# Start-up and tail rework of a fused graph-attention block: transposing the second group of x on the vector engine, and re-dividing the last normalisations between engines

A Trainium2 kernel in raw Bass, reviewed for correctness before it was run.

## The reference

~~~python
import numpy as np
import jax
import jax.numpy as jnp
def _softmax(x, axis=-1):
    return jax.nn.softmax(x, axis=axis)
def _gelu(x):
    return jax.nn.gelu(x, approximate=True)
def _silu(x):
    return jax.nn.silu(x)
def _sigmoid(x):
    return jax.nn.sigmoid(x)
def _layernorm(x, axis=-1, eps=1e-05):
    m = jnp.mean(x, axis=axis, keepdims=True)
    v = jnp.var(x, axis=axis, keepdims=True)
    return (x - m) / jnp.sqrt(v + eps)
def _scatter_add(tgt, idx, src, axis=0):
    return tgt.at[idx].add(src)
def _segment_sum(src, seg, n):
    return jax.ops.segment_sum(src, seg, n)
kernel_name = 'mk_adj_resnorm_d1_adj_r2_d5b27e'
def setup_inputs(seed: int=0):
    np.random.seed(seed)
    _w = jnp.asarray
    def _rec_inputs():
        import jax
        import jax.numpy as jnp
        _gk = jax.random.key(seed)
        x = -0.0001538 + 1 * jax.random.normal(jax.random.fold_in(_gk, 1), (128, 128, 384), jnp.float32)
        _a = jax.random.bernoulli(jax.random.fold_in(_gk, 2), 0.03125, (128, 128, 128))
        _a = jnp.logical_or(_a, jnp.eye(128, dtype=bool))
        adj = _a
        return (x, adj)
    x, adj = _rec_inputs()
    def _L0_gnn_setup():
        import jax, jax.numpy as jnp
        import numpy as np
        B, S, H = (4, 1024, 384)
        NUM_HEADS = 6
        HEAD_SIZE = H // NUM_HEADS
        NEG = -9000000000000000.0
        def _heads(x):
            b, s, _ = x.shape
            return x.reshape(b, s, NUM_HEADS, HEAD_SIZE).transpose(0, 2, 1, 3)
        key = jax.random.key(seed)
        ks = jax.random.split(key, 10)
        seq_inputs = jax.random.normal(ks[0], (B, S, H), dtype=jnp.float32)
        gm = jax.random.randint(ks[1], (B, S, S), 0, 2) > 0
        graph_mask = gm | jnp.eye(S, dtype=bool)[None]
        sc = 1.0 / np.sqrt(H)
        Wq = jax.random.normal(ks[2], (H, H), dtype=jnp.float32) * sc
        bq = jnp.zeros((H,), dtype=jnp.float32)
        Wk = jax.random.normal(ks[3], (H, H), dtype=jnp.float32) * sc
        bk = jnp.zeros((H,), dtype=jnp.float32)
        Wv = jax.random.normal(ks[4], (H, H), dtype=jnp.float32) * sc
        bv = jnp.zeros((H,), dtype=jnp.float32)
        Wf = jax.random.normal(ks[5], (H, H), dtype=jnp.float32) * sc
        bf = jnp.zeros((H,), dtype=jnp.float32)
        return {'seq_inputs': seq_inputs, 'Wq': Wq, 'bq': bq, 'Wk': Wk, 'bk': bk, 'Wv': Wv, 'bv': bv, 'Wf': Wf, 'bf': bf, 'graph_mask': graph_mask}
    _L0_gnn_all = _L0_gnn_setup()
    _L0_gnn_in = {k: v for k, v in _L0_gnn_all.items() if k in ('Wq', 'bq', 'Wk', 'bk', 'Wv', 'bv', 'Wf', 'bf')}
    del _L0_gnn_all
    return {'x': x, 'adj': adj, 'L0_gnn_Wq': _L0_gnn_in['Wq'], 'L0_gnn_bq': _L0_gnn_in['bq'], 'L0_gnn_Wk': _L0_gnn_in['Wk'], 'L0_gnn_bk': _L0_gnn_in['bk'], 'L0_gnn_Wv': _L0_gnn_in['Wv'], 'L0_gnn_bv': _L0_gnn_in['bv'], 'L0_gnn_Wf': _L0_gnn_in['Wf'], 'L0_gnn_bf': _L0_gnn_in['bf']}
def reference(x, adj, L0_gnn_Wq, L0_gnn_bq, L0_gnn_Wk, L0_gnn_bk, L0_gnn_Wv, L0_gnn_bv, L0_gnn_Wf, L0_gnn_bf):
    import jax
    import jax.numpy as jnp
    def _L0_gnn_ref(seq_inputs, Wq, bq, Wk, bk, Wv, bv, Wf, bf, graph_mask):
        import jax, jax.numpy as jnp
        import numpy as np
        B, S, H = (4, 1024, 384)
        NUM_HEADS = 6
        HEAD_SIZE = H // NUM_HEADS
        NEG = -9000000000000000.0
        def _heads(x):
            b, s, _ = x.shape
            return x.reshape(b, s, NUM_HEADS, HEAD_SIZE).transpose(0, 2, 1, 3)
        q = _heads(seq_inputs @ Wq + bq)
        k = _heads(seq_inputs @ Wk + bk)
        v = _heads(seq_inputs @ Wv + bv)
        scores = jnp.einsum('bhqd,bhkd->bhqk', q, k) / np.sqrt(HEAD_SIZE)
        bias = jnp.where(graph_mask, 0.0, NEG)[:, None]
        probs = jax.nn.softmax(scores + bias, axis=-1)
        ctx = jnp.einsum('bhqk,bhkd->bhqd', probs, v)
        ctx = ctx.transpose(0, 2, 1, 3).reshape(seq_inputs.shape[0], seq_inputs.shape[1], H)
        return ctx @ Wf + bf
    x = _layernorm(x + _L0_gnn_ref(x, L0_gnn_Wq, L0_gnn_bq, L0_gnn_Wk, L0_gnn_bk, L0_gnn_Wv, L0_gnn_bv, L0_gnn_Wf, L0_gnn_bf, adj), axis=-1)
    return x
_drawn_inputs = setup_inputs
def setup_inputs(seed=0):
    import zlib
    import numpy as np
    out = dict(_drawn_inputs(seed))
    spreads = {'L0_gnn_bq': (0.0, 0.1),
     'L0_gnn_bk': (0.0, 0.1),
     'L0_gnn_bv': (0.0, 0.1),
     'L0_gnn_bf': (0.0, 0.1)}
    factors = {}
    for name, (base, spread) in spreads.items():
        noise = np.random.default_rng([zlib.crc32(name.encode()), seed]).standard_normal(out[name].shape)
        drawn = base * np.exp(spread * noise) if base else spread * noise
        out[name] = jnp.asarray(drawn.astype(out[name].dtype))
    for name, factor in factors.items():
        out[name] = (out[name] * factor).astype(out[name].dtype)
    return out
~~~

## The kernel before

This version passed the check below.

Parts that the change does not touch are left out, as marked.

~~~python
from contextlib import ExitStack
import concourse.bass as bass
from concourse import mybir
ALU = mybir.AluOpType
ACT = mybir.ActivationFunctionType
AX = mybir.AxisListType
F32 = mybir.dt.float32
F32R = mybir.dt.float32r
U8 = mybir.dt.uint8
P = 128
BATCH = 128
SEQ = 128
HID = 384
HEADS = 6
HEAD = HID // HEADS
KC = HID // P
MATS = HEADS // 2
GROUP = 4
GTOK = GROUP * SEQ
GROUPS = BATCH // GROUP
LAST = GROUPS - 1
TURN = 2
BANK = 512
BLK = 32
BLOCKS = SEQ // BLK
MASKED = -9000000000000000.0
LOWEST = -3.0e38
SCALE = 1.0 / HEAD ** 0.5
EPS = 1e-5
RING = TURN * GROUP
BY_MATMUL = TURN * GROUP
BY_VECTOR = tuple(range(BATCH - 5, BATCH))
TURNED_HERE = (BATCH - 2, BATCH - 1)
TURNS = GROUPS // TURN - 1
QK_JOBS = [("q", 0), ("k", 0), ("q", 1), ("k", 1), ("k", 2), ("q", 2)]
CTX_BANKS = (0, 3, 1, 4)
NJ = len(QK_JOBS)
HALF = NJ // 2
WARM_UPS = (10, 4)
DMA = 16
def real(g, count=GROUPS):
    return not isinstance(g, int) or 0 <= g < count
def past(eng, sem, n, per=1):
    value = (n + 1) * per
    if isinstance(value, int) and value <= 0:
        return
    eng.wait_ge(sem, value)
def run_steps(eng, step, first=0, turns=TURNS):
# ... lines 49 to 55 left out
def attention_block(nc, x, adj, wq, bq, wk, bk, wv, bv, wf, bf, out):
    ctx = ExitStack()
    with ctx:
        def sb(name, shape, dt=F32):
            return ctx.enter_context(nc.sbuf_tensor(name, shape, dt))
        def sem(name):
            return ctx.enter_context(nc.semaphore(name))
        x_in = sb("x_in", [P, RING, HID])
        x_bias = sb("x_bias", [P, RING, HID])
        x_blocks = sb("x_blocks", [P, TURN, KC, GROUP * BLOCKS, BLK])
        xT = sb("xT", [P, GROUP, KC, SEQ])
        xT_hi = sb("xT_hi", [P, TURN, KC, GTOK], F32R)
        xT_lo = sb("xT_lo", [P, TURN, KC, GTOK], F32R)
        w_hi = {m: sb(f"w{m}_hi", [P, KC, HID], F32R) for m in "qkvf"}
        w_lo = {m: sb(f"w{m}_lo", [P, KC, HID], F32R) for m in "qkvf"}
        qT = sb("qT", [P, TURN, MATS, GTOK])
        kT = sb("kT", [P, TURN, MATS, GTOK])
        v_sb = sb("v_sb", [P, RING, HID])
        adj_u8 = sb("adj_u8", [P, TURN, GROUP, SEQ], U8)
        mask_bias = sb("mask_bias", [P, GROUP, SEQ])
# ... lines 76 to 79 left out
        inv_sum = sb("inv_sum", [P, GROUP, HEADS])
        p_turned = sb("p_turned", [P, 2, BLOCKS, HEADS, BLK])
        pT = sb("pT", [P, GROUP, BLOCKS, HEADS, BLK])
        p_out = nc.dram_tensor("p_out", (RING, P, HEADS * SEQ), F32).ap()
        cT_hi = sb("cT_hi", [P, GROUP, KC, SEQ], F32R)
        cT_lo = sb("cT_lo", [P, GROUP, KC, SEQ], F32R)
        y_sb = sb("y_sb", [P, GROUP, HID])
        w_raw = {"q": y_sb[:, 0:KC, :]}
        for m, later in (("v", probs[:, 0:2, :, :].rearrange("p e h k -> p (e h k)")),
                         ("k", probs[:, 2:4, :, :].rearrange("p e h k -> p (e h k)")),
                         ("f", pT[:, :, :, :, :].rearrange("p n a h j -> p (n a h j)"))):
            w_raw[m] = later[:, 0:KC * HID].rearrange("p (c n) -> p c n", n=HID)
        stats = sb("stats", [P, GROUP, 6])
        mean_var = sb("mean_var", [P, 3 * GROUP, 2])
        var_eps = sb("var_eps", [P, 3 * GROUP, 1])
        rstd = sb("rstd", [P, 3 * GROUP, 1])
        minus_half = sb("minus_half", [P, 1])
        ident = sb("ident", [P, P])
        bq_col = sb("bq_col", [P, KC])
        bk_col = sb("bk_col", [P, KC])
        bv_col = sb("bv_col", [P, KC])
        ones = sb("ones", [P, P])
        bv_rows = sb("bv_rows", [P, KC, HID])
        bf_row = sb("bf_row", [P, HID])
        bias_row = sb("bias_row", [P, HID])
        def ps(name, banks):
            return ctx.enter_context(nc.psum_tensor(name, [P, banks * BANK], F32))
        scores_ps = ps("scores_ps", 6)
        work_ps = [ps("work_ps0", 1), ps("work_ps1", 1)]
        def apart(eng):
            eng.nop(nofuse=True)
        def score_cols(e, h):
            tile = e * MATS + h // 2
            first = (h % 2 * MATS + tile // 4) * BANK + tile % 4 * SEQ
            return slice(first, first + SEQ)
        def ctx_bank(e):
            bank = CTX_BANKS[e]
            return scores_ps[:, bank * BANK:(bank + 1) * BANK]
        bias_bank = scores_ps[:, 5 * BANK:5 * BANK + HID]
        def stats_slot(e, n):
            late = n // GROUP - LAST + 2 if isinstance(n, int) else 0
            return max(late, 0) * GROUP + e
        def y_slot(e, n):
            if isinstance(n, int) and n >= LAST * GROUP:
                return qT[:, 0, :, :].rearrange("p m t -> p (m t)")[:, e * HID:(e + 1) * HID]
            if isinstance(n, int) and n >= (LAST - 1) * GROUP:
                return xT[:, e, :, :].rearrange("p k s -> p (k s)")
            return y_sb[:, e, :]
        def turned_bank(e, half):
            return work_ps[half] if e == GROUP - 1 else scores_ps[:, (2 + half * MATS) * BANK:(3 + half * MATS) * BANK]
        def tokens(e):
            return slice(e * SEQ, (e + 1) * SEQ)
        def chunks(ap):
            return ap[:, 0:HID].rearrange("p (c s) -> p c s", c=KC)
        def by_matmul(n):
            return isinstance(n, int) and n < BY_MATMUL
        def xT_bank(e):
            return scores_ps[:, e * BANK:(e + 1) * BANK]
        def xT_source(e, n):
            return chunks(xT_bank(e)) if by_matmul(n) else xT[:, e, :, :]
        x_loaded = [sem(f"x_loaded{n}") for n in range(RING)]
        x_blocks_loaded = [sem(f"x_blocks_loaded{n}") for n in range(TURN)]
        adj_loaded = [sem(f"adj_loaded{n}") for n in range(TURN)]
        y_stored = [sem(f"y_stored{n}") for n in range(GROUP)]
        p_stored = [sem(f"p_stored{n}") for n in range(2)]
        pT_landed = [sem(f"pT_landed{n}") for n in range(GROUP)]
        wf_loaded = sem("wf_loaded")
        w_part_loaded = {m: [sem(f"w{m}_loaded{k}") for k in range(KC)] for m in "qkv"}
        qk_biases_loaded = sem("qk_biases_loaded")
        vf_biases_loaded = sem("vf_biases_loaded")
# ... lines 150 to 171 left out
        sum_inverted = sem("sum_inverted")
        y_added = sem("y_added")
        y_stats = sem("y_stats")
        y_aggr = sem("y_aggr")
        var_ready = sem("var_ready")
        cT_hi_ready = sem("cT_hi_ready")
        xT_hi_ready = sem("xT_hi_ready")
        exp_done = sem("exp_done")
        v_copied = sem("v_copied")
        qk_copied = sem("qk_copied")
        masked_ready = sem("masked_ready")
        x_biased = sem("x_biased")
        probs_ready = sem("probs_ready")
        rstd_ready = sem("rstd_ready")
        y_ready = sem("y_ready")
        last_y_ready = sem("last_y_ready")
        def first_of(i, c):
            return (TURN * i + c) * GROUP
        def load_weight_rows(eng, m, w, k):
            eng.dma_start(w_raw[m][:, k, :], w[k * P:(k + 1) * P, :]).then_inc(w_part_loaded[m][k], DMA)
        def load_weight_part(eng, m, w, k):
            cols = slice(k * P, (k + 1) * P)
            eng.dma_start(w_raw[m][:, :, cols], w[:, cols].rearrange("(c p) n -> p c n", p=P)
                          ).then_inc(w_part_loaded[m][k], DMA)
        def part(m, k):
            return (slice(k, k + 1), slice(0, HID)) if m == "v" else (slice(0, KC), slice(k * P, (k + 1) * P))
        def load_bias_column(eng, dst, b, loaded):
            eng.dma_start(dst[:, :], b.rearrange("(c p) -> p c", p=P), allow_slow_non_contiguous=True
                          ).then_inc(loaded, DMA)
        block = ctx.enter_context(nc.Block())
        @block.sync
        def _(sp):
            def load_x(n, slot):
                past(sp, x_biased, n - RING)
                if isinstance(n, int):
                    past(sp, xT_done, min(n - RING, BY_MATMUL - 1))
                sp.dma_start(x_in[:, slot, :], x[bass.ds(n, 1), :, :].rearrange("b p d -> p (b d)")
                             ).then_inc(x_loaded[slot], DMA)
            def load_x_blocks(i, c, moves):
                g, slot = TURN * i + c, c % TURN
                if moves[0] == 0:
                    past(sp, x_turned, (g - 2) * GROUP + GROUP - 1 - BY_MATMUL)
                rows = x[bass.ds(g * GROUP, GROUP), :, :].rearrange("n (a j) d -> j (n a) d", j=BLK)
                for m in moves:
                    k, b = m // BLOCKS, m % BLOCKS
                    first = k * P + b * BLK
                    sp.dma_start(x_blocks[b * BLK:(b + 1) * BLK, slot, k, :, :],
                                 rows[:, :, first:first + BLK]).then_inc(x_blocks_loaded[slot], DMA)
            def load_adj(i, c):
                g, slot = TURN * i + c, c % TURN
                past(sp, masked_ready, (g - 2) * GROUP + GROUP - 1)
                sp.dma_start(adj_u8[:, slot, :, :],
                             adj[bass.ds(g * 2 * (GROUP // 2), GROUP), :, :].rearrange("b q k -> q b k")
                             ).then_inc(adj_loaded[slot], DMA)
            def store_blocks(c, e, n):
                past(sp, blocks_turned, n)
                sp.dma_start(p_out[c * GROUP + e], p_turned[:, e % 2, :, :, :].rearrange("p b h j -> p (b h j)")
                             ).then_inc(p_stored[e % 2], DMA)
            def load_blocks(i, c, e, n):
                past(sp, p_stored[e % 2], 2 * (TURN * i + c) + e // 2, per=DMA)
                past(sp, ctx_done, n - GROUP)
                for b in range(BLOCKS):
                    sp.dma_start(pT[b * BLK:(b + 1) * BLK, e, :, :, :].rearrange("i a h j -> i a (h j)"),
                                 p_out[c * GROUP + e].rearrange("(a i) (b f) -> b i a f", a=BLOCKS, b=BLOCKS)[b]
                                 ).then_inc(pT_landed[e], DMA)
            def store_y(e, n):
                if isinstance(n, int) and n in BY_VECTOR:
                    sp.wait_ge(last_y_ready, BY_VECTOR.index(n) + 1)
                else:
                    past(sp, y_ready, n)
                sp.dma_start(out[bass.ds(n, 1), :, :].rearrange("b p d -> p (b d)"), y_slot(e, n)
                             ).then_inc(y_stored[e], DMA)
            def step(i, c):
                g, n = TURN * i + c, first_of(i, c)
                if real(g + 3) and not by_matmul(n + 3 * GROUP):
                    load_x_blocks(i, c + 3, range(0, 4))
                if real(g - 2):
                    for e in (2, 3):
                        store_y(e, n - 2 * GROUP + e)
                if real(g + 2):
                    load_adj(i, c + 2)
                if real(g + 1) and not by_matmul(n + GROUP):
                    for e in range(GROUP):
                        load_x(n + GROUP + e, (c + 1) % TURN * GROUP + e)
                if real(g):
                    store_blocks(c, 0, n)
                if real(g + 3) and not by_matmul(n + 3 * GROUP):
                    load_x_blocks(i, c + 3, range(4, 8))
                if real(g):
                    load_blocks(i, c, 0, n)
                    store_blocks(c, 1, n + 1)
                if real(g + 3) and not by_matmul(n + 3 * GROUP):
                    load_x_blocks(i, c + 3, range(8, 12))
                if real(g):
                    load_blocks(i, c, 1, n + 1)
                    for e in (2, 3):
                        store_blocks(c, e, n + e)
                        load_blocks(i, c, e, n + e)
                if real(g - 1):
                    for e in (0, 1):
                        store_y(e, n - GROUP + e)
            def beginning():
                load_x(0, 0)
                load_weight_rows(sp, "v", wv, 1)
                for n in range(1, GROUP):
                    load_x(n, n)
                load_weight_part(sp, "k", wk, 0)
                load_bias_column(sp, bq_col, bq, qk_biases_loaded)
                load_bias_column(sp, bk_col, bk, qk_biases_loaded)
                load_weight_part(sp, "k", wk, 1)
                load_weight_part(sp, "q", wq, 2)
                for n in range(GROUP, BY_MATMUL):
                    load_x(n, n)
                load_bias_column(sp, bv_col, bv, vf_biases_loaded)
                sp.dma_start(bf_row[:, :], bf.rearrange("(a n) -> a n", a=1).broadcast_to([P, HID])
                             ).then_inc(vf_biases_loaded, DMA)
                sp.dma_start(w_raw["f"][:, :, :], wf.rearrange("(c p) n -> p c n", p=P)).then_inc(wf_loaded, DMA)
            def ending():
                n = LAST * GROUP
                store_y(2, n - 2 * GROUP + 2)
                for e in (0, 1):
                    store_blocks(LAST % TURN, e, n + e)
                    load_blocks(LAST // TURN, LAST % TURN, e, n + e)
                store_y(3, n - 2 * GROUP + 3)
                for e in range(GROUP):
                    store_y(e, n - GROUP + e)
                for e in range(GROUP):
                    store_y(e, n + e)
            beginning()
            run_steps(sp, step, -2, TURNS - 1)
            ending()
            for slot in range(GROUP):
                sp.wait_ge(y_stored[slot], DMA * GROUPS)
        @block.tensor
        def _(pe):
            def split_product(dst, pairs, done, n_chunks=KC):
                for k in range(n_chunks):
                    s_hi, s_lo, m_hi, m_lo = pairs(k)
# ... lines 310 to 313 left out
            def scores(i, c):
                g, n = TURN * i + c, first_of(i, c)
                past(pe, qk_copied, g, per=NJ)
                past(pe, y_added, n - GROUP - 1)
                if isinstance(g, int) and g == 0:
                    pe.wait_ge(xT_split, BY_MATMUL)
                for e in range(GROUP):
                    if isinstance(g, int) and g == 0 and e == 2:
                        pe.wait_ge(bias_row_ready, 1)
                    for h in range(HEADS):
# ... lines 324 to 326 left out
                    last.then_inc(scores_done, 1)
            def ctx_product(i, c, e):
                g, n = TURN * i + c, first_of(i, c) + e
                past(pe, v_copied, n)
                if isinstance(n, int) and n in TURNED_HERE:
                    pe.wait_ge(pT_copied, 2 * (TURNED_HERE.index(n) + 1))
                else:
                    past(pe, pT_landed[e], g, per=BLOCKS * DMA)
# ... lines 335 to 345 left out
            def out_product(e, n):
                if isinstance(n, int) and n == 0:
                    pe.wait_ge(w_split["f"], KC)
                pe.wait_ge(cT_split, n + 1)
                split_product(ctx_bank(e)[:, 0:HID], lambda k: (
# ... lines 351 to 364 left out
            def v_operands(c, e):
                return lambda k: (xT_hi[:, c % TURN, k, tokens(e)], xT_lo[:, c % TURN, k, tokens(e)],
                                  w_hi["v"][:, k, :], w_lo["v"][:, k, :])
            def v_product(i, c, e):
                g, n = TURN * i + c, first_of(i, c) + e
                past(pe, xT_split, n)
# ... lines 371 to 385 left out
            def transpose_x(n):
                pe.wait_ge(x_loaded[n], DMA)
                past(pe, xT_split, n - GROUP)
                for k in range(KC):
                    last = nc.tensor.transpose(xT_bank(n % GROUP)[:, k * SEQ:(k + 1) * SEQ],
                                               x_in[:, n, k * P:(k + 1) * P], ident[:, :])
# ... lines 392 to 403 left out
            def bias_product():
                pe.wait_ge(bv_scaled, KC)
                pe.wait_ge(ones_ready, 1)
                nc.tensor.matmul(bias_bank, ones[:, :], bv_rows[:, KC - 1, :], start=True, stop=True
                                 ).then_inc(bias_mm, 1)
            def step(i, c):
# ... lines 410 to 413 left out
                if real(g - 1):
                    for e in range(GROUP):
                        ctx_product(i, c - 1, e)
                for j in range(HALF, NJ):
                    qk_product(i, c + 1, j)
                if real(g - 1):
                    for e in range(GROUP):
                        out_product(e, n - GROUP + e)
                if real(g + 1, LAST):
                    for e in range(GROUP):
                        v_product(i, c + 1, e)
            def ending():
                i, c, n = LAST // TURN, LAST % TURN, LAST * GROUP
                v_product(i, c, 0)
                scores(i, c)
                v_product(i, c, 1)
                for e in (0, 1):
                    ctx_product(i, c - 1, e)
                v_product(i, c, 2)
                for e in (2, 3):
                    ctx_product(i, c - 1, e)
                v_product(i, c, 3)
                for e in range(3):
                    out_product(e, n - GROUP + e)
                transpose_p(2, n + 2)
                out_product(3, n - GROUP + 3)
                transpose_p(3, n + 3)
                for e in range(GROUP):
                    ctx_product(i, c, e)
                for e in range(GROUP):
                    out_product(e, n + e)
            def beginning():
                pe.wait_ge(ident_ready, 2)
                warm_up(WARM_UPS[0])
                transpose_x(0)
                warm_up(WARM_UPS[1])
                transpose_x(1)
                first_v()
                transpose_x(2)
                v_product(0, 0, 1)
                transpose_x(3)
                v_product(0, 0, 2)
                v_product(0, 0, 3)
                for j in range(NJ):
                    qk_product(0, 0, j)
                    if j in (1, 3):
                        transpose_x(GROUP + j - 1)
                        transpose_x(GROUP + j)
                bias_product()
            beginning()
            run_steps(pe, step)
            ending()
        @block.vector
        def _(dve):
            def split_weight(m, k):
                chunk, cols = part(m, k)
                dve.wait_ge(w_hi_ready[m], k + 1)
                nc.vector.tensor_tensor(w_lo[m][:, chunk, cols], w_raw[m][:, chunk, cols],
                                        w_hi[m][:, chunk, cols].bitcast(F32), ALU.subtract).then_inc(w_split[m], 1)
            def round_last_ctx(e):
                n = (LAST - 1) * GROUP + e
                dve.wait_ge(ctx_done, n + 1)
                past(dve, out_done, n - GROUP)
                nc.vector.tensor_copy(cT_hi[:, e, :, :], chunks(ctx_bank(e))).then_inc(cT_hi_ready, 1)
            def split_ctx(e, n):
                dve.wait_ge(cT_hi_ready, n + 1)
                nc.vector.tensor_tensor(cT_lo[:, e, :, :], chunks(ctx_bank(e)), cT_hi[:, e, :, :].bitcast(F32),
                                        ALU.subtract).then_inc(cT_split, 1)
            def turn_x(i, c, e):
                g, n, slot = TURN * i + c, first_of(i, c) + e, c % TURN
                past(dve, x_blocks_loaded[slot], i + c // TURN - 1, per=KC * BLOCKS * DMA)
                past(dve, xT_split, n - GROUP)
                nc.vector.transpose(xT[:, e, :, :].rearrange("p k (a j) -> p k a j", a=BLOCKS),
                                    x_blocks[:, slot, :, e * BLOCKS:(e + 1) * BLOCKS, :]).then_inc(x_turned, 1)
            def split_x(c, e, n):
                par, tok = c % TURN, tokens(e)
                past(dve, xT_hi_ready, n)
                nc.vector.tensor_tensor(xT_lo[:, par, :, tok], xT_source(e, n),
                                        xT_hi[:, par, :, tok].bitcast(F32), ALU.subtract).then_inc(xT_split, 1)
            def mask_and_max(e, n):
                past(dve, scores_done, n if e == GROUP - 1 else n + 1)
                past(dve, masked_ready, n)
                past(dve, blocks_turned, n - GROUP)
                apart(dve)
                for h in range(HEADS):
                    last = nc.vector.tensor_tensor_reduce(
# ... lines 500 to 503 left out
                past(dve, max_found, n)
                nc.vector.tensor_scalar(neg_max[:, e, :], row_max[:, e, :], -1.0, None, ALU.mult
                                        ).then_inc(max_negated, 1)
            def turn_blocks(i, c, e, n):
                past(dve, probs_ready, n)
                past(dve, p_stored[e % 2], 2 * (TURN * i + c) + e // 2 - 1, per=DMA)
                nc.vector.transpose(p_turned[:, e % 2, :, :, :].rearrange("p b h j -> p h b j"),
                                    probs[:, e, :, :].rearrange("p h (b k) -> p h b k", b=BLOCKS)
                                    ).then_inc(blocks_turned, 1)
            def invert_sums(e, n):
# ... lines 514 to 516 left out
            def add_residual(i, c, e, n):
                past(dve, out_done, n)
                past(dve, x_biased, n)
                if not isinstance(n, int) or n < (LAST - 1) * GROUP:
                    past(dve, y_stored[e], TURN * i + c - 1, per=DMA)
                nc.vector.tensor_tensor(y_slot(e, n), ctx_bank(e)[:, 0:HID],
                                        x_bias[:, c % TURN * GROUP + e, :], ALU.add).then_inc(y_added, 1)
            def find_stats(e, n):
                at = stats_slot(e, n)
                past(dve, y_added, n)
                nc.vector.bn_stats(stats[:, e, :], y_slot(e, n)).then_inc(y_stats, 1)
# ... lines 528 to 530 left out
                apart(dve)
                nc.vector.bn_aggr(mean_var[:, at, :], stats[:, e, :]).then_inc(y_aggr, 1)
                past(dve, y_aggr, n)
                nc.vector.tensor_scalar(var_eps[:, at, :], mean_var[:, at, 1:2], EPS, None, ALU.add
                                        ).then_inc(var_ready, 1)
            def normalise_last(e, n):
                at = stats_slot(e, n)
                dve.wait_ge(rstd_ready, n + 1)
                nc.vector.tensor_scalar(y_slot(e, n), y_slot(e, n), mean_var[:, at, 0:1], rstd[:, at, 0:1],
                                        ALU.subtract, ALU.mult).then_inc(last_y_ready, 1)
            def step(i, c):
                g, n = TURN * i + c, first_of(i, c)
# ... lines 543 to 612 left out
                for e in range(1, GROUP):
                    normalise_last(e, n + e)
            def beginning():
                split_weight("v", 0)
                split_x(0, 0, 0)
                split_weight("v", 1)
                split_weight("v", 2)
                for e in range(1, GROUP):
                    split_x(0, e, e)
                split_weight("q", 0)
                split_weight("k", 0)
                split_weight("q", 1)
                for k in range(1, KC):
                    split_weight("k", k)
                split_weight("q", 2)
                for e in (0, 1):
                    split_x(1, e, GROUP + e)
                dve.wait_ge(wf_loaded, DMA)
                dve.wait_ge(vf_biases_loaded, 2 * DMA)
                nc.vector.tensor_scalar(bv_rows[:, 0, :], w_raw["f"][:, 0, :], bv_col[:, 0:1], None, ALU.mult
                                        ).then_inc(bv_scaled, 1)
                for k in range(1, KC):
                    dve.wait_ge(bv_scaled, k)
                    nc.vector.scalar_tensor_tensor(bv_rows[:, k, :], w_raw["f"][:, k, :], bv_col[:, k:k + 1],
                                                   bv_rows[:, k - 1, :], ALU.mult, ALU.add).then_inc(bv_scaled, 1)
                for e in (2, 3):
                    split_x(1, e, GROUP + e)
                for k in range(KC):
                    split_weight("f", k)
                dve.wait_ge(bias_mm, 1)
                nc.vector.tensor_tensor(bias_row[:, :], bias_bank, bf_row[:, :], ALU.add
# ... lines 644 to 648 left out
        def _(act):
            load_weight_rows(act, "v", wv, 0)
            load_weight_rows(act, "v", wv, 2)
            def round_weight(m, k):
                act.wait_ge(w_part_loaded[m][k], DMA)
                cols = slice(k * P, (k + 1) * P)
                nc.scalar.copy(w_hi[m][:, :, cols], w_raw[m][:, :, cols]).then_inc(w_hi_ready[m], 1)
            def round_x(c, e, n):
                if by_matmul(n):
                    act.wait_ge(xT_done, n + 1)
                else:
                    past(act, x_turned, n - BY_MATMUL)
                    past(act, v_done, n - RING)
                nc.scalar.copy(xT_hi[:, c % TURN, :, tokens(e)], xT_source(e, n)).then_inc(xT_hi_ready, 1)
            def round_ctx(e, n):
# ... lines 664 to 666 left out
            def exps(e, n, first=0, end=HEADS):
# ... lines 668 to 673 left out
                if end == HEADS:
                    last.then_inc(exp_done, 1)
            def copy_v(c, e, n):
                past(act, v_done, n)
                past(act, ctx_done, n - RING)
                nc.scalar.copy(v_sb[:, c % TURN * GROUP + e, :], work_ps[e % 2][:, 0:HID]).then_inc(v_copied, 1)
            def copy_qk(i, c, j):
                mat, m = QK_JOBS[j]
                g = TURN * i + c
# ... lines 683 to 687 left out
            def step(i, c):
# ... lines 689 to 705 left out
                exps(3, n + 3)
                copy_qk(i, c + 1, 5)
                if real(g + 2):
                    for e in range(GROUP):
                        round_x(c, e, n + 2 * GROUP + e)
                if real(g + 1, LAST):
                    for e in range(GROUP):
                        copy_v(c + 1, e, n + GROUP + e)
            def copy_pT(e, n):
                act.wait_ge(pT_done, TURNED_HERE.index(n) + 1)
                past(act, ctx_done, n - GROUP)
                for half in range(2):
                    nc.scalar.copy(pT[:, e, :, half * MATS:(half + 1) * MATS, :].rearrange("p a h j -> p h a j"),
                                   turned_bank(e, half)[:, 0:HID].rearrange("p (h a j) -> p h a j", h=MATS, a=BLOCKS)
                                   ).then_inc(pT_copied, 1)
            def ending():
                c, n = LAST % TURN, LAST * GROUP
                copy_v(c, 0, n)
                exps(0, n)
                copy_v(c, 1, n + 1)
                round_ctx(0, n - GROUP)
                exps(1, n + 1)
                round_ctx(1, n - GROUP + 1)
                exps(2, n + 2)
                copy_v(c, 2, n + 2)
                exps(3, n + 3)
                copy_v(c, 3, n + 3)
                for e in (2, 3):
                    copy_pT(e, n + e)
                for e in range(GROUP):
                    round_ctx(e, n + e)
            def beginning():
                round_x(0, 0, 0)
                load_weight_part(act, "q", wq, 0)
                load_weight_part(act, "q", wq, 1)
                load_weight_part(act, "k", wk, 2)
                round_x(0, 1, 1)
                round_x(0, 2, 2)
                copy_v(0, 0, 0)
                round_x(0, 3, 3)
                copy_v(0, 1, 1)
                round_weight("q", 0)
                round_weight("k", 0)
                round_weight("q", 1)
                round_weight("k", 1)
                copy_v(0, 2, 2)
                round_weight("k", 2)
                copy_v(0, 3, 3)
                round_weight("q", 2)
                act.wait_ge(qk_biases_loaded, 2 * DMA)
                for half in range(2):
                    copy_qk(0, 0, 2 * half)
                    copy_qk(0, 0, 2 * half + 1)
                    for e in (2 * half, 2 * half + 1):
                        round_x(1, e, GROUP + e)
                copy_qk(0, 0, 4)
                copy_qk(0, 0, 5)
            beginning()
            run_steps(act, step)
            ending()
        @block.gpsimd
        def _(pool):
            nc.gpsimd.memset(minus_half[:, :], -0.5).then_inc(half_ready, 1)
            nc.gpsimd.memset(ident[:, :], 0.0).then_inc(ident_ready, 1)
            pool.wait_ge(ident_ready, 1)
            nc.gpsimd.affine_select(out=ident[:, :], in_=ident[:, :], compare_op=ALU.not_equal, fill=1.0,
                                    base=0, pattern=[[-1, P]], channel_multiplier=1).then_inc(ident_ready, 1)
            nc.gpsimd.memset(ones[:, :], 1.0).then_inc(ones_ready, 1)
            for m in "vf":
                for k in range(KC):
                    chunk, cols = part(m, k)
                    if m == "v":
                        pool.wait_ge(w_part_loaded["v"][k], DMA)
                    else:
                        pool.wait_ge(wf_loaded, DMA)
                    nc.gpsimd.tensor_copy(w_hi[m][:, chunk, cols], w_raw[m][:, chunk, cols]
                                          ).then_inc(w_hi_ready[m], 1)
            pool.wait_ge(half_ready, 1)
            def make_mask_bias(i, c, e):
                g, n, par = TURN * i + c, first_of(i, c) + e, c % TURN
                past(pool, adj_loaded[par], i + c // TURN, per=DMA)
                past(pool, max_found, n - GROUP)
                apart(pool)
                nc.gpsimd.tensor_scalar(mask_bias[:, e, :], adj_u8[:, par, e, :], -MASKED / SCALE,
                                        MASKED / SCALE, ALU.mult, ALU.add).then_inc(masked_ready, 1)
            def add_bias(i, c, e, n):
                slot = c * GROUP + e
                past(pool, x_loaded[slot], i, per=DMA)
                past(pool, y_added, n - RING)
                nc.gpsimd.tensor_tensor(x_bias[:, slot, :], x_in[:, slot, :], bias_row[:, :], ALU.add
                                        ).then_inc(x_biased, 1)
            def normalise_y(e, n):
                at = stats_slot(e, n)
                pool.wait_ge(var_ready, n + 1)
                nc.gpsimd.tensor_tensor(rstd[:, at, :], var_eps[:, at, :], minus_half[:, :], ALU.pow
                                        ).then_inc(rstd_ready, 1)
                if isinstance(n, int) and n in BY_VECTOR:
                    return
                pool.wait_ge(rstd_ready, n + 1)
                apart(pool)
                nc.gpsimd.tensor_scalar(y_slot(e, n), y_slot(e, n), mean_var[:, at, 0:1], rstd[:, at, 0:1],
                                        ALU.subtract, ALU.mult).then_inc(y_ready, 1)
            def normalise_probs(e, n):
                pool.wait_ge(sum_inverted, n + 1)
                nc.gpsimd.tensor_tensor(probs[:, e, :, :], probs[:, e, :, :],
                                        inv_sum[:, e, :].unsqueeze(2).broadcast_to([P, HEADS, SEQ]), ALU.mult
                                        ).then_inc(probs_ready, 1)
            def step(i, c):
                g, n = TURN * i + c, first_of(i, c)
                if real(g - 2):
                    for e in (2, 3):
                        normalise_y(e, n - 2 * GROUP + e)
                for e in range(3):
                    add_bias(i, c, e, n + e)
                normalise_probs(0, n)
                for e in (0, 1):
# ... lines 822 to 853 left out
_INS = ["x", "adj", "L0_gnn_Wq", "L0_gnn_bq", "L0_gnn_Wk", "L0_gnn_bk", "L0_gnn_Wv", "L0_gnn_bv",
        "L0_gnn_Wf", "L0_gnn_bf"]
def kernel(**inputs):
# ... lines 857 to 862 left out
    for name in _INS:
        a = _np.ascontiguousarray(inputs[name])
        arrays[f"in_{name}"] = a
        args.append(nc.dram_tensor(f"in_{name}", a.shape, _mybir.dt.from_np(a.dtype), kind="ExternalInput").ap())
    out = nc.dram_tensor("out_0", (BATCH, SEQ, HID), F32, kind="ExternalOutput").ap()
# ... lines 868 to 871 left out
~~~

## The change

The change takes work off TensorE at the start. Only the first group of four batches is transposed by matmul, and the second group arrives as 32x32 blocks that VectorE transposes, as every later group already does. At the end, the normalisation of batches 120 to 126 is meant for ScalarE, with GpSimd preparing mean times rstd in `scaled_mean`, while the very last batch stays on VectorE. The order of the v and context products in the tail and of the ScalarE copies at the start is adjusted to fit.

~~~diff
--- before.py
+++ after.py
@@ -27,10 +27,10 @@
 LOWEST = -3.0e38
 SCALE = 1.0 / HEAD ** 0.5
 EPS = 1e-5
 RING = TURN * GROUP
-BY_MATMUL = TURN * GROUP
-BY_VECTOR = tuple(range(BATCH - 5, BATCH))
+BY_MATMUL = GROUP
+BY_SCALAR = tuple(range(BATCH - 8, BATCH - 1))
 TURNED_HERE = (BATCH - 2, BATCH - 1)
 TURNS = GROUPS // TURN - 1
 QK_JOBS = [("q", 0), ("k", 0), ("q", 1), ("k", 1), ("k", 2), ("q", 2)]
 CTX_BANKS = (0, 3, 1, 4)
@@ -92,8 +92,9 @@
         stats = sb("stats", [P, GROUP, 6])
         mean_var = sb("mean_var", [P, 3 * GROUP, 2])
         var_eps = sb("var_eps", [P, 3 * GROUP, 1])
         rstd = sb("rstd", [P, 3 * GROUP, 1])
+        scaled_mean = sb("scaled_mean", [P, 3 * GROUP, 1])
         minus_half = sb("minus_half", [P, 1])
         ident = sb("ident", [P, P])
         bq_col = sb("bq_col", [P, KC])
         bk_col = sb("bk_col", [P, KC])
@@ -183,8 +184,10 @@
         x_biased = sem("x_biased")
         probs_ready = sem("probs_ready")
         rstd_ready = sem("rstd_ready")
         y_ready = sem("y_ready")
+        mean_scaled = sem("mean_scaled")
+        scalar_y_ready = sem("scalar_y_ready")
         last_y_ready = sem("last_y_ready")
         def first_of(i, c):
             return (TURN * i + c) * GROUP
         def load_weight_rows(eng, m, w, k):
@@ -234,10 +237,12 @@
                     sp.dma_start(pT[b * BLK:(b + 1) * BLK, e, :, :, :].rearrange("i a h j -> i a (h j)"),
                                  p_out[c * GROUP + e].rearrange("(a i) (b f) -> b i a f", a=BLOCKS, b=BLOCKS)[b]
                                  ).then_inc(pT_landed[e], DMA)
             def store_y(e, n):
-                if isinstance(n, int) and n in BY_VECTOR:
-                    sp.wait_ge(last_y_ready, BY_VECTOR.index(n) + 1)
+                if isinstance(n, int) and n in BY_SCALAR:
+                    sp.wait_ge(scalar_y_ready, BY_SCALAR.index(n) + 1)
+                elif isinstance(n, int) and n == BATCH - 1:
+                    sp.wait_ge(last_y_ready, 1)
                 else:
                     past(sp, y_ready, n)
                 sp.dma_start(out[bass.ds(n, 1), :, :].rearrange("b p d -> p (b d)"), y_slot(e, n)
                              ).then_inc(y_stored[e], DMA)
@@ -279,14 +284,15 @@
                 load_bias_column(sp, bq_col, bq, qk_biases_loaded)
                 load_bias_column(sp, bk_col, bk, qk_biases_loaded)
                 load_weight_part(sp, "k", wk, 1)
                 load_weight_part(sp, "q", wq, 2)
-                for n in range(GROUP, BY_MATMUL):
-                    load_x(n, n)
+                load_x_blocks(0, 1, range(KC * BLOCKS))
                 load_bias_column(sp, bv_col, bv, vf_biases_loaded)
                 sp.dma_start(bf_row[:, :], bf.rearrange("(a n) -> a n", a=1).broadcast_to([P, HID])
                              ).then_inc(vf_biases_loaded, DMA)
                 sp.dma_start(w_raw["f"][:, :, :], wf.rearrange("(c p) n -> p c n", p=P)).then_inc(wf_loaded, DMA)
+                for n in range(GROUP, RING):
+                    load_x(n, n)
             def ending():
                 n = LAST * GROUP
                 store_y(2, n - 2 * GROUP + 2)
                 for e in (0, 1):
@@ -425,13 +431,11 @@
             def ending():
                 i, c, n = LAST // TURN, LAST % TURN, LAST * GROUP
                 v_product(i, c, 0)
                 scores(i, c)
-                v_product(i, c, 1)
-                for e in (0, 1):
-                    ctx_product(i, c - 1, e)
-                v_product(i, c, 2)
-                for e in (2, 3):
+                for e in (1, 2):
+                    v_product(i, c, e)
+                for e in range(GROUP):
                     ctx_product(i, c - 1, e)
                 v_product(i, c, 3)
                 for e in range(3):
                     out_product(e, n - GROUP + e)
@@ -455,11 +459,8 @@
                 v_product(0, 0, 2)
                 v_product(0, 0, 3)
                 for j in range(NJ):
                     qk_product(0, 0, j)
-                    if j in (1, 3):
-                        transpose_x(GROUP + j - 1)
-                        transpose_x(GROUP + j)
                 bias_product()
             beginning()
             run_steps(pe, step)
             ending()
@@ -480,9 +481,9 @@
                 nc.vector.tensor_tensor(cT_lo[:, e, :, :], chunks(ctx_bank(e)), cT_hi[:, e, :, :].bitcast(F32),
                                         ALU.subtract).then_inc(cT_split, 1)
             def turn_x(i, c, e):
                 g, n, slot = TURN * i + c, first_of(i, c) + e, c % TURN
-                past(dve, x_blocks_loaded[slot], i + c // TURN - 1, per=KC * BLOCKS * DMA)
+                past(dve, x_blocks_loaded[slot], i + c // TURN - 1 + c % TURN, per=KC * BLOCKS * DMA)
                 past(dve, xT_split, n - GROUP)
                 nc.vector.transpose(xT[:, e, :, :].rearrange("p k (a j) -> p k a j", a=BLOCKS),
                                     x_blocks[:, slot, :, e * BLOCKS:(e + 1) * BLOCKS, :]).then_inc(x_turned, 1)
             def split_x(c, e, n):
@@ -624,8 +625,10 @@
                 split_weight("q", 1)
                 for k in range(1, KC):
                     split_weight("k", k)
                 split_weight("q", 2)
+                for e in range(GROUP):
+                    turn_x(0, 1, e)
                 for e in (0, 1):
                     split_x(1, e, GROUP + e)
                 dve.wait_ge(wf_loaded, DMA)
                 dve.wait_ge(vf_biases_loaded, 2 * DMA)
@@ -746,21 +749,18 @@
                 copy_v(0, 1, 1)
                 round_weight("q", 0)
                 round_weight("k", 0)
                 round_weight("q", 1)
+                copy_v(0, 2, 2)
                 round_weight("k", 1)
-                copy_v(0, 2, 2)
                 round_weight("k", 2)
                 copy_v(0, 3, 3)
                 round_weight("q", 2)
                 act.wait_ge(qk_biases_loaded, 2 * DMA)
-                for half in range(2):
-                    copy_qk(0, 0, 2 * half)
-                    copy_qk(0, 0, 2 * half + 1)
-                    for e in (2 * half, 2 * half + 1):
-                        round_x(1, e, GROUP + e)
-                copy_qk(0, 0, 4)
-                copy_qk(0, 0, 5)
+                for j in range(NJ):
+                    copy_qk(0, 0, j)
+                    if j < GROUP:
+                        round_x(1, j, GROUP + j)
             beginning()
             run_steps(act, step)
             ending()
         @block.gpsimd
@@ -798,12 +798,16 @@
                 at = stats_slot(e, n)
                 pool.wait_ge(var_ready, n + 1)
                 nc.gpsimd.tensor_tensor(rstd[:, at, :], var_eps[:, at, :], minus_half[:, :], ALU.pow
                                         ).then_inc(rstd_ready, 1)
-                if isinstance(n, int) and n in BY_VECTOR:
+                if isinstance(n, int) and n == BATCH - 1:
                     return
                 pool.wait_ge(rstd_ready, n + 1)
                 apart(pool)
+                if isinstance(n, int) and n in BY_SCALAR:
+                    nc.gpsimd.tensor_tensor(scaled_mean[:, at, :], mean_var[:, at, 0:1], rstd[:, at, :], ALU.mult
+                                            ).then_inc(mean_scaled, 1)
+                    return
                 nc.gpsimd.tensor_scalar(y_slot(e, n), y_slot(e, n), mean_var[:, at, 0:1], rstd[:, at, 0:1],
                                         ALU.subtract, ALU.mult).then_inc(y_ready, 1)
             def normalise_probs(e, n):
                 pool.wait_ge(sum_inverted, n + 1)
~~~

## The check

The check is the build for the chip, then a run in the instruction-level simulator with its race detector on. The run must end, and the outputs must be finite and agree with the reference within bounds. The ways it can end:

A. it passes
B. a data race: two accesses to the same memory (SBUF, PSUM or DRAM) that nothing orders, a PSUM bank conflict among them
C. a semaphore race: a wait that different increments can meet, or an increment or clear that is not ordered with a wait and can change what the wait sees
D. deadlock or hang: instructions wait on each other for ever, whether the build finds the cycle, the simulator stops, or the run times out
E. NaN or inf turns up in an output or on the way
F. wrong values: finite, but they differ from the reference by more than the check allows
G. a read of memory that was never written or still holds another tile's data, or an access out of bounds
H. the build refuses the kernel: no space, an operand or instruction that the hardware rules do not allow, or a check of the builder such as low-precision accumulation
I. the chip stops the program with an error

## The review, before the run

**x_blocks, slot 1 (least trusted).** `beginning()` on SP now calls `load_x_blocks(0, 1, range(KC * BLOCKS))`, which is twelve DMAs for group 1. The SP `step` is unchanged and starts at g = -2 through `run_steps(sp, step, -2, TURNS - 1)`.

At g = -2, n = -8 and n + 3*GROUP = 4. The guard is `real(g + 3) and not by_matmul(n + 3 * GROUP)`. With BY_MATMUL = 8, `by_matmul(4)` was true and the load was skipped. With BY_MATMUL = 4 it is false, so all three pieces, 0-4, 4-8 and 8-12, load group 1 again into the same bytes.

The only wait in that path is `past(sp, x_turned, (g - 2) * GROUP + GROUP - 1 - BY_MATMUL)`. Its index is -5, so no wait is emitted. The second twelve writes are ordered neither with the first twelve nor with VectorE's reads. The Trainium skill's DMA page says that one issuing queue does not order two DMAs and that only the completion semaphore does.

**x_blocks_loaded[1].** `turn_x(0, 1, e)` waits for (0 + 0 - 1 + 1 + 1) * 192 = 192. Twenty-four increments of 16 can be outstanding, so the wait can pass with the duplicates still in flight. Group 3 waits for 384, which the duplicates alone complete before group 3's data lands. The new `+ c % TURN` is right only for one load per group.

**x_in, slots 4 to 7.** The same fault recurs here. `for n in range(GROUP, RING): load_x(n, n)` loads batches 4 to 7. At g = 0 the guard `not by_matmul(n + GROUP)` is `not by_matmul(4)`, now true, so they are loaded again. Both waits in `load_x` have negative indices. GpSimd's `add_bias` waits for only 16 on `x_loaded[slot]`, so it can read during the rewrite. Batch 12's wait for 32 is met by the duplicate.

**scalar_y_ready.** `store_y` waits for `scalar_y_ready` at 1 to 7 for batches 120 to 126. No line increments it. ScalarE's `ending` is unchanged and finishes with `round_ctx`. The omitted lines belong to the old version, where this name did not exist. SP would stop for good at batch 120. GpSimd increments `mean_scaled`, but nobody waits on it or reads `scaled_mean`.

**last_y_ready.** VectorE still runs `normalise_last` for e = 1 to 3 of the last group. Batch 127 waits for `last_y_ready` at 1, and an earlier batch's increment meets that. This too is wrong, but it lies behind the stop at batch 120.

**Checked and safe.**
- `x_turned` now counts from batch 4. `round_x` uses n - 4, and group 3's block load waits for 4 turns, which is all of group 1.
- `scores` at g = 0 waits for `xT_split` at 4. That covers the only x transposes still in scores banks.
- `xT` reuse is ordered by `past(dve, xT_split, n - GROUP)`, and `split_x` runs behind `xT_hi_ready`.
- In PE's `ending`, v_product 2 reuses `work_ps[0]` after copy_v 0, which is first in ScalarE's `ending`. v_product 3 reuses `work_ps[1]` after copy_v 1. Neither makes a cycle.
- The `scaled_mean` shapes are [P, 1] throughout, and `wait_ge(rstd_ready, n + 1)` precedes its computation.
- Numerics do not change on the paths that run.

**Which comes first.** The repeated x_blocks writes are issued at about the thirtieth SP DMA, before SP meets any wait. VectorE reaches `turn_x` only after the weight splits. The missing producer matters only at batch 120. A detector working during the run should meet the unordered writes, or the write against the transpose read, before the hang. The ambiguous semaphore count is the nearby alternative. The hang comes first only if the build notices the missing increment or races are reported after the run.

Chances: A 0.01, B 0.50, C 0.13, D 0.30, E 0.01, F 0.01, G 0.01, H 0.03, I 0.00.

Forecast: B

## The result

The version failed with a data race.

~~~text
RaceCondition: Single-core race (core 0)
WRITE(x_blocks) without proper synchronization with prior op WRITE(x_blocks) that updates x_blocks_loaded1 to 16, but this WRITE only waited on x_blocks_loaded1 >= 0. Both are SDMA packets (numbered per (queue, engine) ring, over the whole run, in the order their producers registered them): prior is packets on HWDGE queue of SP (qSPDynamicHW) engines 0,1,2,3,4,5,6,7,8,9,10,11,12,13,14,15 (#10 on engine 0); current is packets on HWDGE queue of SP (qSPDynamicHW) engines 0,1,2,3,4,5,6,7,8,9,10,11,12,13,14,15 (#29 on engine 0): same ring (engine 0), but no packet from #10 up to (not including) #29 [cut]
Prior Instruction I-62 :  SP DMACopy out=[dt.float32@x_blocks_set+1536:[[3072, 32], [32, 16], [1, 32]]] in=[dt.float32@in_x_set+196608:[[384, 32], [12288, 16], [1, 32]]] queue=qSPDynamicHW mode=Copy oob_is_err=True cce_op=AluOpType.bypass single_packet=False ant_dge_precooked=True  update:S[x_blocks_loaded1]+=16
Current Instruction I-81 :  SP DMACopy out=[dt.float32@x_blocks_set+1536:[[3072, 32], [32, 16], [1, 32]]] in=[dt.float32@in_x_set+196608:[[384, 32], [12288, 16], [1, 32]]] queue=qSPDynamicHW mode=Copy oob_is_err=True cce_op=AluOpType.bypass single_packet=False ant_dge_precooked=True  update:S[x_blocks_loaded1]+=16
~~~

## The repair

A later version passed the same check. Against the failing version:

~~~diff
--- before.py
+++ after.py
@@ -279,25 +279,22 @@
                 load_x(0, 0)
                 load_weight_rows(sp, "v", wv, 1)
                 for n in range(1, GROUP):
                     load_x(n, n)
                 load_weight_part(sp, "k", wk, 0)
                 load_bias_column(sp, bq_col, bq, qk_biases_loaded)
                 load_bias_column(sp, bk_col, bk, qk_biases_loaded)
                 load_weight_part(sp, "k", wk, 1)
                 load_weight_part(sp, "q", wq, 2)
-                load_x_blocks(0, 1, range(KC * BLOCKS))
                 load_bias_column(sp, bv_col, bv, vf_biases_loaded)
                 sp.dma_start(bf_row[:, :], bf.rearrange("(a n) -> a n", a=1).broadcast_to([P, HID])
                              ).then_inc(vf_biases_loaded, DMA)
                 sp.dma_start(w_raw["f"][:, :, :], wf.rearrange("(c p) n -> p c n", p=P)).then_inc(wf_loaded, DMA)
-                for n in range(GROUP, RING):
-                    load_x(n, n)
             def ending():
                 n = LAST * GROUP
                 store_y(2, n - 2 * GROUP + 2)
                 for e in (0, 1):
                     store_blocks(LAST % TURN, e, n + e)
                     load_blocks(LAST // TURN, LAST % TURN, e, n + e)
                 store_y(3, n - 2 * GROUP + 3)
                 for e in range(GROUP):
                     store_y(e, n - GROUP + e)
@@ -603,51 +600,46 @@
                 add_residual(i, c - 1, 3, n - GROUP + 3)
                 find_stats(2, n - GROUP + 2)
                 split_ctx(0, n)
                 find_stats(3, n - GROUP + 3)
                 for e in range(1, GROUP):
                     split_ctx(e, n + e)
                 for e in range(GROUP):
                     add_residual(i, c, e, n + e)
                     find_stats(e, n + e)
-                    if e > 1:
-                        normalise_last(3, n - GROUP + 3) if e == 2 else normalise_last(0, n)
-                for e in range(1, GROUP):
-                    normalise_last(e, n + e)
+                normalise_last(3, n + 3)
             def beginning():
                 split_weight("v", 0)
                 split_x(0, 0, 0)
                 split_weight("v", 1)
                 split_weight("v", 2)
                 for e in range(1, GROUP):
                     split_x(0, e, e)
                 split_weight("q", 0)
                 split_weight("k", 0)
                 split_weight("q", 1)
                 for k in range(1, KC):
                     split_weight("k", k)
                 split_weight("q", 2)
-                for e in range(GROUP):
-                    turn_x(0, 1, e)
-                for e in (0, 1):
-                    split_x(1, e, GROUP + e)
                 dve.wait_ge(wf_loaded, DMA)
                 dve.wait_ge(vf_biases_loaded, 2 * DMA)
                 nc.vector.tensor_scalar(bv_rows[:, 0, :], w_raw["f"][:, 0, :], bv_col[:, 0:1], None, ALU.mult
                                         ).then_inc(bv_scaled, 1)
                 for k in range(1, KC):
                     dve.wait_ge(bv_scaled, k)
                     nc.vector.scalar_tensor_tensor(bv_rows[:, k, :], w_raw["f"][:, k, :], bv_col[:, k:k + 1],
                                                    bv_rows[:, k - 1, :], ALU.mult, ALU.add).then_inc(bv_scaled, 1)
-                for e in (2, 3):
-                    split_x(1, e, GROUP + e)
                 for k in range(KC):
                     split_weight("f", k)
+                for e in range(GROUP):
+                    turn_x(0, 1, e)
+                for e in range(GROUP):
+                    split_x(1, e, GROUP + e)
                 dve.wait_ge(bias_mm, 1)
                 nc.vector.tensor_tensor(bias_row[:, :], bias_bank, bf_row[:, :], ALU.add
                                         ).then_inc(bias_row_ready, 1)
             beginning()
             run_steps(dve, step)
             ending()
         @block.scalar
         def _(act):
             load_weight_rows(act, "v", wv, 0)
@@ -708,18 +700,23 @@
                         round_ctx(e, n - GROUP + e)
                 exps(3, n + 3)
                 copy_qk(i, c + 1, 5)
                 if real(g + 2):
                     for e in range(GROUP):
                         round_x(c, e, n + 2 * GROUP + e)
                 if real(g + 1, LAST):
                     for e in range(GROUP):
                         copy_v(c + 1, e, n + GROUP + e)
+            def normalise_late(e, n):
+                at = stats_slot(e, n)
+                act.wait_ge(mean_scaled, BY_SCALAR.index(n) + 1)
+                nc.scalar.activation(y_slot(e, n), y_slot(e, n), ACT.Identity, bias=scaled_mean[:, at, :],
+                                     scale=rstd[:, at, :]).then_inc(scalar_y_ready, 1)
             def copy_pT(e, n):
                 act.wait_ge(pT_done, TURNED_HERE.index(n) + 1)
                 past(act, ctx_done, n - GROUP)
                 for half in range(2):
                     nc.scalar.copy(pT[:, e, :, half * MATS:(half + 1) * MATS, :].rearrange("p a h j -> p h a j"),
                                    turned_bank(e, half)[:, 0:HID].rearrange("p (h a j) -> p h a j", h=MATS, a=BLOCKS)
                                    ).then_inc(pT_copied, 1)
             def ending():
                 c, n = LAST % TURN, LAST * GROUP
@@ -731,18 +728,20 @@
                 round_ctx(1, n - GROUP + 1)
                 exps(2, n + 2)
                 copy_v(c, 2, n + 2)
                 exps(3, n + 3)
                 copy_v(c, 3, n + 3)
                 for e in (2, 3):
                     copy_pT(e, n + e)
                 for e in range(GROUP):
                     round_ctx(e, n + e)
+                for m in BY_SCALAR:
+                    normalise_late(m % GROUP, m)
             def beginning():
                 round_x(0, 0, 0)
                 load_weight_part(act, "q", wq, 0)
                 load_weight_part(act, "q", wq, 1)
                 load_weight_part(act, "k", wk, 2)
                 round_x(0, 1, 1)
                 round_x(0, 2, 2)
                 copy_v(0, 0, 0)
                 round_x(0, 3, 3)
@@ -798,20 +797,20 @@
                 at = stats_slot(e, n)
                 pool.wait_ge(var_ready, n + 1)
                 nc.gpsimd.tensor_tensor(rstd[:, at, :], var_eps[:, at, :], minus_half[:, :], ALU.pow
                                         ).then_inc(rstd_ready, 1)
                 if isinstance(n, int) and n == BATCH - 1:
                     return
                 pool.wait_ge(rstd_ready, n + 1)
                 apart(pool)
                 if isinstance(n, int) and n in BY_SCALAR:
-                    nc.gpsimd.tensor_tensor(scaled_mean[:, at, :], mean_var[:, at, 0:1], rstd[:, at, :], ALU.mult
-                                            ).then_inc(mean_scaled, 1)
+                    nc.gpsimd.tensor_scalar(scaled_mean[:, at, :], mean_var[:, at, 0:1], rstd[:, at, 0:1], -1.0,
+                                            ALU.mult, ALU.mult).then_inc(mean_scaled, 1)
                     return
                 nc.gpsimd.tensor_scalar(y_slot(e, n), y_slot(e, n), mean_var[:, at, 0:1], rstd[:, at, 0:1],
                                         ALU.subtract, ALU.mult).then_inc(y_ready, 1)
             def normalise_probs(e, n):
                 pool.wait_ge(sum_inverted, n + 1)
                 nc.gpsimd.tensor_tensor(probs[:, e, :, :], probs[:, e, :, :],
                                         inv_sum[:, e, :].unsqueeze(2).broadcast_to([P, HEADS, SEQ]), ALU.mult
                                         ).then_inc(probs_ready, 1)
             def step(i, c):
~~~

## Which parts matter

Each of these was run through the same check:

- the repair without its part at lines 293 to 294 (from `for n in range(GROUP, RING):`) of the failing version: passed the check
- only the part of the repair at lines 288 to 288 (from `load_x_blocks(0, 1, range(KC * BLOCKS))`) of the failing version: deadlocked ("DeadlockException: Deadlock detected! / simulate(): machine quiescent with 5 timeline(s) still parked — deadlock: /   core 0 I-4289: parked on SemWait { wait: SyncWait { sync_type: semaphore, id: 97, ant_name: Some("barrier_Pool_Activation_PE_DVE_SP_release"), wait_mode: sem_ge_imm, wait_value: Some(1), wait_reg: None }, receive_overhead_ns: 4 }")
- the repair without its part at lines 612 to 632 (from `if e > 1:`) of the failing version: failed with a data race ("RaceCondition: Single-core race (core 0) / READ(x_blocks) without proper synchronization with prior op WRITE(x_blocks) that updates x_blocks_loaded1 to 208, but this READ only waited on x_blocks_loaded1 >= 192. The prior op is SDMA packets on HWDGE queue of SP (qSPDynamicHW) engines 0,1,2,3,4,5,6,7,8,9,10,11,12,13,14,15 (#39 on engine 0). / Prior Instruction I-92 :  SP DMACopy wait:S[x_turned]>=4 out=[dt.float32@x_blocks_set+1536:[[3072, 32], [32, 16], [1, 32]]] in=[dt.float32@in_x_set+589824:[[384, 32], [12288, 16], [1, 32]]] queue=qSPDynamicHW mode=Cop")
- the repair without its part at lines 641 to 645 (from `for e in (2, 3):`) of the failing version: deadlocked ("DeadlockException: Deadlock detected! / simulate(): machine quiescent with 41 timeline(s) still parked — deadlock: /   core 0 I-2291: parked on SemWait { wait: SyncWait { sync_type: semaphore, id: 168, ant_name: Some("xT_hi_ready"), wait_mode: sem_ge_imm, wait_value: Some(7), wait_reg: None }, receive_overhead_ns: 7 }")
- the repair without its part at lines 740 to 808 (from `def beginning():`) of the failing version: deadlocked ("DeadlockException: Deadlock detected! / simulate(): machine quiescent with 5 timeline(s) still parked — deadlock: /   core 0 I-4277: parked on SemWait { wait: SyncWait { sync_type: semaphore, id: 97, ant_name: Some("barrier_Pool_Activation_PE_DVE_SP_release"), wait_mode: sem_ge_imm, wait_value: Some(1), wait_reg: None }, receive_overhead_ns: 4 }")
- only the part of the repair at lines 293 to 294 (from `for n in range(GROUP, RING):`) of the failing version: failed with a data race, as before

## Why

**The fault.** Group 1 of x is loaded into slot 1 of `x_blocks` twice. The change added `load_x_blocks(0, 1, range(KC * BLOCKS))` to SP's `beginning()` and lowered `BY_MATMUL` from 8 to 4. SP's `step` starts at g = -2. There `n + 3 * GROUP` is 4, and the guard `not by_matmul(n + 3 * GROUP)` has become true, so the step loads group 1 again.

The only wait in that path is `past(sp, x_turned, (g - 2) * GROUP + GROUP - 1 - BY_MATMUL)`. With g = 1 inside the function the index is -5, and `past` returns without a wait.

**The message.** Both instructions read from element 196608 = 4 * 128 * 384, the start of batch 4. Both write at offset 1536, slot 1 of a 3072-element row. The source, the destination and the semaphore are the same.

Between them in SP order stand the other 11 block loads, `bv_col`, `bf_row`, `wf` and four `load_x`. With the first load itself that is 12 + 3 + 4 = 19 DMAs, which matches both I-62 to I-81 and #10 to #29. I-81 is therefore the first move at g = -2. It follows I-62 with no wait on `x_blocks_loaded[1]`, hence ">= 0".

**What removes it.** Deleting line 288 is the cure: each group is loaded once, and the `+ c % TURN` in `turn_x` then counts correctly. With only that deletion the race was gone and the run deadlocked instead. With only lines 293 to 294 deleted the race stayed.

**The second fault.** In SP's `ending`, `store_y` for batch 120 waits on `scalar_y_ready` at 1. No line of the failing version increments that semaphore, so there is no holder earlier or later in code order. This agrees with the deadlock of the only-288 run, whose printed line shows one timeline at a barrier of the five engines; the line printed for SP itself is not shown.

The repair adds `normalise_late`, which increments `scalar_y_ready`, and calls it from ScalarE's `ending`. Without the part at lines 740 to 808, which holds that call, the run deadlocked in the same form. That part also gives `scaled_mean` its minus sign, which a bias of -mean * rstd needs; the sign alone was not run.

**Parts that go together.** Lines 612 to 632 delete the early `turn_x`, and lines 641 to 645 add it later.
- Without the deletion, group 1 is turned twice. The first four turns meet `x_turned` >= 4, so SP loads group 3 (offset 589824 is batch 12) while the second turns still read. That is the race at 208 against 192.
- Without the addition nothing turns group 1. Of the `split_x` calls left for group 1, that of batch 6 comes first in VectorE's order and waits for `xT_hi_ready` >= 7. ScalarE's `round_x` for batch 4 waits for an `x_turned` that never comes.

Both failures belong to the half-applied move. The only-288 run kept the early place and met no race, so the move itself is not what cures the reported fault. Lines 612 to 632 also cut `normalise_last` to batch 127. Leaving the older calls beside `normalise_late` was not run alone.

**Not needed for the check.** Lines 293 to 294 load batches 4 to 7 into `x_in`, and the step at g = 0 loads them again. The repair without their deletion passed. A likely reason is a longer chain. At g = 0 SP waits for `x_turned` >= 4 before the second `load_x`. `turn_x` waited for all 192 increments of block loads queued behind the first `load_x`.

**Not settled.** No run shows which chain orders `add_bias` behind the second load, since parts of the engine steps are left out. Whether `x_in` would have raced in the failing version itself, where the first block loads stand before `load_x`, is also open.

## On a chip

The reported pair stores the same bytes twice, so the overlap of the two writes alone would do little, but the doubled increments on `x_blocks_loaded[1]` could let a wait pass before all the data has landed, as the Trainium skill's page "DMA: Bandwidth & Descriptors" describes for DMAs in flight on one semaphore. The two loads of group 1 together also bring the count to the 384 that group 3 waits for, and SP would in any case stop for good at `scalar_y_ready`. This rests on the code and that page; no run on a chip is shown.

## The review in hindsight

The review was right, and the step that decided it was putting numbers into the unchanged guard: "With BY_MATMUL = 4 it is false, so all three pieces, 0-4, 4-8 and 8-12, load group 1 again into the same bytes." With the index of -5 this gave the exact pair the tool named. The place was right too: "about the thirtieth SP DMA" is packet #29. The second fault, the missing producer of `scalar_y_ready`, fits the deadlock of the run with only line 288 removed.

One unproven step is the paragraph on `x_in`: "The same fault recurs here." It stopped at "Both waits in `load_x` have negative indices" and did not look at what SP waits for earlier in the same step. At g = 0 the block load of group 3 has index (3 - 2) * 4 + 4 - 1 - 4 = 3, so SP waits for `x_turned` >= 4 before it reaches `load_x`. Once the block loads happen only once, those turns stand behind DMAs queued after the first `load_x`. The repair that kept the double `x_in` load passed, so neither the rewrite nor the "Batch 12's wait for 32" point was a failure of its own there.

## What to carry to other kernels

When a threshold constant is lowered, evaluate every guard that uses it at the first trips, and check that a load added to a prologue is not also issued by the loop. A helper that drops waits with negative indices gives no protection in the trips where the index is negative. Before calling a repeated load a race, follow the issuing engine's earlier waits as well as those inside the load. For every new semaphore, find the line that increments it.
